# A change to a kernel

A Trainium2 kernel in raw Bass. Each change is traced through the code before it is run; then its result is given, and at the end why.

## The inputs

From the reference program:

~~~python
kernel_name = 'mk_xattn_ffn_d1_seqx_r8_2c93f0'
~~~

The reference program's inputs, by name, type and shape:

~~~text
x: float32 [16, 128, 256]
ctx_512: float32 [16, 128, 64]
L0_xattn_Wc: float32 [256, 256]
L0_xattn_bc: float32 [256]
L0_ffn_W1: float32 [1024, 256]
L0_ffn_b1: float32 [1024]
L0_ffn_W2: float32 [256, 1024]
L0_ffn_b2: float32 [256]
L0_ffn_s_act1: float32 [1]
L0_ffn_s_act2: float32 [1]
~~~

## The kernel

This version passes the check below. Parts that the changes do not touch are left out, as marked.

~~~python
import concourse.bass as bass
from concourse import mybir
from contextlib import ExitStack
def xattn_ffn(nc, x, ctx_512, Wc, bc, W1, b1, W2, b2, s_act1, s_act2, out):
    f32, bf16 = mybir.dt.float32, mybir.dt.bfloat16
    RMAX = bass.bass_isa.ReduceOp.max
    ALU, ACT, AX = mybir.AluOpType, mybir.ActivationFunctionType, mybir.AxisListType
    NB, S, D = x.shape
    DK = ctx_512.shape[2]
    F = W1.shape[0]
    H, G = 16, 4
    HD = D // H
    HG = H // G
    NH = H + G
    W = D + DK
    COMBO = 6
    KR = COMBO * HD
    KM = KR + 2
    DH = D // 128
    NF = F // 128
    RING = 4
    LAST = 4
    NG = 4
    BG = NB // NG
    TG = BG * S
    EPS = 1e-5
    MAGIC = 1.5 * 2.0 ** 23
    QMAX, QMIN, UMAX = 7.0, -8.0, 15.0
    IMAX = 2.0 ** 22
    es = ExitStack()
    with es:
        def sb(name, shape, dt):
            return es.enter_context(nc.sbuf_tensor(name, shape, dt))
        def sem(name):
            return es.enter_context(nc.semaphore(name))
        X = sb("X", [S, NB, D], f32)
        QK = sb("QK", [S, NB + 1, W], f32)
        X1 = sb("X1", [S, NB, D], f32)
        Y = sb("Y", [S, NB, D], bf16)
        PARTS = sb("PARTS", [S, 2, NH, COMBO, HD], bf16)
        REST = sb("REST", [S, 2, W], f32)
        QS = sb("QS", [KM, RING, H, S], bf16)
        KS = sb("KS", [KM, RING, G, S], bf16)
        NMAX = sb("NMAX", [S, 2, H], f32)
        NMP = sb("NMP", [S, 2, 2 * H], bf16)
        NMT = sb("NMT", [2 * H, 2, S], bf16)
        V1 = sb("V1", [S, 2, G, 32], f32)
        PR = sb("PR", [S, 2, G, HG * S], f32)
        OT = sb("OT", [128, HG * S], f32)
        RSUM = sb("RSUM", [S, H], f32)
        ON = sb("ON", [S, G, HG, HD], f32)
        ONT = sb("ONT", [128, DH, S], f32)
# ... lines 53 to 61 left out
        YA = sb("YA", [S, 2, D], f32)
        YB = sb("YB", [S, 2, D], f32)
        HALF = sb("HALF", [S, NB], f32)
        IDF = sb("IDF", [128, 128], f32)
        IDB = sb("IDB", [128, 128], bf16)
        MAG = sb("MAG", [128, 1], f32)
        BC = sb("BC", [S, D], f32)
        B2 = sb("B2", [S, D], f32)
        B2Q = sb("B2Q", [S, D], f32)
        B1 = sb("B1", [128, NF], f32)
        B1Q = sb("B1Q", [128, NF], f32)
        SA = sb("SA", [128, 2], f32)
        SC = sb("SC", [128, 16], f32)
        WCR = sb("WCR", [128, DH, D], f32)
        WCT = sb("WCT", [128, DH, D], f32)
        W1R = sb("W1R", [128, NF, D], f32)
        W2R = sb("W2R", [128, DH, F], f32)
        W1Q = sb("W1Q", [128, NF, D], bf16)
        W2Q = sb("W2Q", [128, DH, F], bf16)
        W1T = sb("W1T", [128, DH, F], bf16)
        W2T = sb("W2T", [128, NF, D], bf16)
        YT = sb("YT", [128, 2, DH, TG], bf16)
        HF = sb("HF", [128, 2, TG], f32)
        HM = sb("HM", [128, 2, TG], f32)
        HQ = sb("HQ", [128, 2, NF, TG], bf16)
        OUT = sb("OUT", [S, 2, BG, D], f32)
        TB1 = sb("TB1", [128, NF], f32)
        TB2 = sb("TB2", [S, D], f32)
        AMAX = sb("AMAX", [128, 2], f32)
        EPST = sb("EPST", [128, 1], f32)
        WARM = sb("WARM", [128, 1], f32)
        def bank(name):
            return es.enter_context(nc.psum_tensor(name, [128, 512], f32))
        P_MAX = [bank("P_MAX0"), bank("P_MAX1")]
        P_EXP = [bank("P_EXP0"), bank("P_EXP1")]
        P_QT = bank("P_QT")
        P_KT = bank("P_KT")
        P_AT = bank("P_AT")
        P_PJ = bank("P_PJ")
        P_H = [P_MAX[0], P_MAX[1], P_EXP[0]]
        P_O = [P_AT, P_PJ]
        P_YT = P_QT
        def as_bf16(t):
            return t[:, :].bitcast(bf16)
        x_in = [sem(f"x_in{c}") for c in range(5)]
        ctx_in = [sem(f"ctx_in{c}") for c in range(2)]
        bc_in, wc_in, w1_in, w2_in, small_in = sem("bc_in"), sem("wc_in"), sem("w1_in"), sem("w2_in"), sem("small_in")
        zeroed, consts_ready = sem("zeroed"), sem("consts_ready")
        ones_done = sem("ones_done")
        st1_done, mv1_done, ve1_done, rs1_done, q_done = (sem(n) for n in ("st1_done", "mv1_done", "ve1_done", "rs1_done", "q_done"))
        part1_done, rest_done, part2_done, part3_done = (sem(n) for n in ("part1_done", "rest_done", "part2_done", "part3_done"))
        xb_done, v1_done = sem("xb_done"), sem("v1_done")
        qt_done, qs0_done, qs1_done = sem("qt_done"), sem("qs0_done"), sem("qs1_done")
        kt_done, ks_done = sem("kt_done"), sem("ks_done")
        smax_done, max_done, nmp1_done, nmp2_done = sem("smax_done"), sem("max_done"), sem("nmp1_done"), sem("nmp2_done")
        nmt_done, nmts_done = sem("nmt_done"), sem("nmts_done")
        nm_row = [sem("nm_row0"), sem("nm_row1")]
        sexp_done, exp_done, at_done, ats_done = sem("sexp_done"), sem("exp_done"), sem("at_done"), sem("ats_done")
# ... lines 120 to 122 left out
        ya_done, yb_done, y_done = sem("ya_done"), sem("yb_done"), sem("y_done")
        wct_done, wcts_done = sem("wct_done"), sem("wcts_done")
        amax_done, amaxall_done, scales = sem("amax_done"), sem("amaxall_done"), sem("scales")
        wm_done, wq_done, wt_done, wts_done = sem("wm_done"), sem("wq_done"), sem("wt_done"), sem("wts_done")
        x1b_done, warm_done = sem("x1b_done"), sem("warm_done")
        yt_done, yts_done, h_done, relu_done, hm_done, hq_done = (sem(n) for n in ("yt_done", "yts_done", "h_done", "relu_done", "hm_done", "hq_done"))
        o_done, res_done = sem("o_done"), sem("res_done")
        out_sent = [sem("out_sent0"), sem("out_sent1")]
        CH = [(0, 1), (1, 4), (4, 8), (8, 12), (12, 16)]
        CC = [(0, 4), (4, 16)]
        AMX, AMA, RMX, SW, S1SW, RS1SW, CH_, S2SW, RS2SW, RSA1, RSA2 = 0, 1, 2, 4, 6, 7, 8, 9, 10, 11, 12
        QH, KH = slice(0, H), slice(H, NH)
        QSLOTS = {1: (QH, slice(0, 3)), 2: (QH, slice(3, 5)), 3: (QH, slice(5, 6))}
        KSLOTS = {1: (KH, slice(1, 6, 2)), 2: (KH, slice(0, 5, 4)), 3: (KH, slice(2, 3))}
        def static(b):
            return isinstance(b, int)
        def there(b, first=0, last=NB - 1):
            return not static(b) or first <= b <= last
        def wait(eng, s, value):
            if not static(value) or value > 0:
                eng.wait_ge(s, value)
        def pipeline(eng, step, head=None):
            head = head or (lambda it, u: None)
            for it in range(LAST):
                head(it, it)
                step(it, it)
            head(LAST, 0)
            with eng.Fori(LAST // RING, NB // RING) as k:
                for u in range(RING):
                    step(k * RING + u, u)
                    head(k * RING + u + 1, (u + 1) % RING)
            for it in range(NB, NB + LAST):
                step(it, it % RING)
                head(it + 1, (it + 1) % RING)
        def nm_rows(it, u, lag):
            return (it - u) * 16 + 32 * ((u - lag) // 2 + 1)
        block = es.enter_context(nc.Block())
        @block.sync
        def _(sp):
            def load_x(c):
                a, b = CH[c]
                sp.dma_start(X[:, a:b, :], x[a:b].rearrange("b s d -> s b d")).then_inc(x_in[c], 16)
            def load_ctx(c):
                a, b = CC[c]
                sp.dma_start(QK[:, a:b, D:W], ctx_512[a:b].rearrange("b s d -> s b d")).then_inc(ctx_in[c], 16)
            load_x(0)
            load_ctx(0)
            load_x(1)
            sp.dma_start(BC[:, :], bc.rearrange("(a n) -> a n", a=1).to_broadcast([S, D])).then_inc(bc_in, 16)
            load_x(2)
            sp.dma_start(WCR[:, :, :], Wc.rearrange("(j p) k -> p j k", p=128)).then_inc(wc_in, 16)
            load_ctx(1)
            load_x(3)
            sp.dma_start(W1R[:, :, :], W1.rearrange("(j p) k -> p j k", p=128)).then_inc(w1_in, 16)
            load_x(4)
            sp.dma_start(W2R[:, :, :], W2.rearrange("(j p) k -> p j k", p=128)).then_inc(w2_in, 16)
            with nc.allow_non_contiguous_dma(reason="1024 biases, one to a partition and tile"):
                sp.dma_start(B1[:, :], b1.rearrange("(j p) -> p j", p=128)).then_inc(small_in, 16)
            sp.dma_start(B2[:, :], b2.rearrange("(a n) -> a n", a=1).to_broadcast([S, D])).then_inc(small_in, 16)
            sp.dma_start(SA[:, 0:1], s_act1.rearrange("(a n) -> a n", a=1).to_broadcast([128, 1])).then_inc(small_in, 16)
            sp.dma_start(SA[:, 1:2], s_act2.rearrange("(a n) -> a n", a=1).to_broadcast([128, 1])).then_inc(small_in, 16)
            def step(it, u):
                b, r = it - 2, (u - 2) % RING
                if there(b):
                    sp.wait_ge(nmts_done, b + 1)
                    for part in range(2):
                        sp.dma_start(QS[KR + part:KR + part + 1, r, :, :],
                                     NMT[part * H:part * H + H, r % 2, :]).then_inc(nm_row[r % 2], 16)
            pipeline(sp, step)
            for n in range(NG):
                sp.wait_ge(res_done, BG * (n + 1))
                sp.dma_start(out[n * BG:(n + 1) * BG].rearrange("b s d -> s b d"),
                             OUT[:, n % 2, :, :]).then_inc(out_sent[n % 2], 16)
            sp.wait_ge(out_sent[0], 16 * (NG // 2))
            sp.wait_ge(out_sent[1], 16 * (NG // 2))
        @block.gpsimd
        def _(pool):
# ... lines 200 to 205 left out
            for t in (IDF, IDB):
                pool.affine_select(out=t[:, :], in_=t[:, :], compare_op=ALU.not_equal, fill=1.0, base=0,
                                   pattern=[[-1, 128]], channel_multiplier=1).then_inc(consts_ready, 1)
            def rstd1(c):
                a, b = CH[c]
                pool.wait_ge(mv1_done, b)
                pool.tensor_scalar(VE1[:, a:b], MV1[:, a:b, 1], EPS, float(HD), ALU.add, ALU.mult).then_inc(ve1_done, 1)
                pool.wait_ge(ve1_done, c + 1)
                pool.tensor_tensor(RS1[:, a:b], VE1[:, a:b], HALF[:, a:b], ALU.pow).then_inc(rs1_done, 1)
            rstd1(0)
            pool.memset(V1[:, :, :, HD:32], 0.0).then_inc(zeroed, 1)
            pool.wait_ge(zeroed, 5)
            pool.memset(V1[:, :, :, HD:HD + 1], 1.0).then_inc(v1_done, 1)
            rstd1(1)
            def rest(b, r):
                pool.wait_ge(part1_done, 2 * (b + 1))
                wait(pool, part3_done, 2 * (b - 1))
                pool.tensor_tensor(REST[:, r % 2, :].rearrange("p (h d) -> p h d", d=HD),
                                   QK[:, b, :].rearrange("p (h d) -> p h d", d=HD),
                                   PARTS[:, r % 2, :, 1, :], ALU.subtract).then_inc(rest_done, 1)
            def part3(b, r):
                pool.wait_ge(part2_done, 2 * (b + 1))
                rest_ = REST[:, r % 2, :].rearrange("p (h d) -> p h d", d=HD)
                for hs, slot in QSLOTS[3], KSLOTS[3]:
                    pool.tensor_tensor(PARTS[:, r % 2, hs, slot, :], rest_[:, hs, :].unsqueeze(2), PARTS[:, r % 2, hs, 4:5, :],
                                       ALU.subtract).then_inc(part3_done, 1)
            rest(0, 0)
            part3(0, 0)
            pool.wait_ge(bc_in, 16)
            def step(it, u):
                if static(it) and it + 2 < len(CH):
                    rstd1(it + 2)
                if static(it) and it == NB:
                    pool.wait_ge(amax_done, 2)
                    pool.partition_all_reduce(AMAX[:, :], SC[:, AMX:AMX + 2], 128, RMAX).then_inc(amaxall_done, 2)
                if there(it + 1, 0, NB):
                    rest(it + 1, (u + 1) % RING)
                if there(it):
                    pool.wait_ge(q_done, it + 1)
                    pool.tensor_tensor(X[:, it, :], X[:, it, :], BC[:, :], ALU.add).then_inc(xb_done, 1)
                if there(it - 2):
                    b, r = it - 2, (u - 2) % RING
                    wait(pool, at_done, b - 1)
                    pool.wait_ge(ctx_in[0 if static(b) and b < CC[0][1] else 1], 16)
                    pool.tensor_copy(V1[:, r % 2, :, 0:HD],
                                     QK[:, b, D:W].rearrange("p (g d) -> p g d", g=G)).then_inc(v1_done, 1)
                if there(it + 1, 0, NB):
                    part3(it + 1, (u + 1) % RING)
                if there(it - 4):
                    b, r = it - 4, (u - 4) % RING
                    pool.wait_ge(mv2_done, b + 1)
                    pool.tensor_tensor(VE2[:, r:r + 1], MV2[:, r, 1:2], EPST[:, :], ALU.add).then_inc(ve2_done, 1)
                    pool.wait_ge(ve2_done, b + 1)
                    pool.tensor_tensor(RS2[:, r:r + 1], VE2[:, r:r + 1], HALF[:, 0:1], ALU.pow).then_inc(rs2_done, 1)
                    if static(b) and b == 0:
                        pool.wait_ge(scales, 1)
                    pool.wait_ge(rs2_done, b + 1)
                    pool.tensor_tensor(RQ2[:, r:r + 1], RS2[:, r:r + 1], SC[:, RSA1:RSA1 + 1], ALU.mult).then_inc(rq2_done, 1)
# ... lines 264 to 269 left out
        def _(dve):
            vec = nc.vector
            vec.memset(KS[KR:KM, :, :, :], 1.0).then_inc(ones_done, 1)
            def stats1(c):
                a, b = CH[c]
                dve.wait_ge(x_in[c], 16)
                for i in range(a, b):
                    vec.bn_stats(ST1[:, i, :], X[:, i, :]).then_inc(st1_done, 1)
                for i in range(a, b):
                    dve.wait_ge(st1_done, i + 1)
                    vec.bn_aggr(MV1[:, i, :], ST1[:, i, :]).then_inc(mv1_done, 1)
            def norm1(c):
                a, b = CH[c]
                dve.wait_ge(rs1_done, c + 1)
                for i in range(a, b):
                    vec.tensor_scalar(QK[:, i, 0:D], X[:, i, :], MV1[:, i, 0:1], RS1[:, i:i + 1],
                                      ALU.subtract, ALU.mult).then_inc(q_done, 1)
            def small(ins, n):
                ins.then_inc(scales, 1)
                dve.wait_ge(scales, n)
            stats1(0)
            stats1(1)
            norm1(0)
            norm1(1)
            dve.wait_ge(small_in, 64)
            small(vec.reciprocal(SC[:, RSA1:RSA1 + 2], SA[:, 0:2]), 1)
            dve.wait_ge(wct_done, 1)
            vec.tensor_copy(WCT[:, :, :], P_PJ[:, :].rearrange("p (j n) -> p j n", j=DH)).then_inc(wcts_done, 1)
            def row_max(b, r, g):
                i = b * HG + g
                dve.wait_ge(smax_done, i + 1)
                if g == 0:
                    wait(dve, nmp2_done, b - 1)
                vec.tensor_reduce(NMAX[:, r % 2, g * HG:(g + 1) * HG],
                                  P_MAX[g % 2][:, :].rearrange("p (h t) -> p h t", t=S),
                                  AX.X, ALU.max, negate=True).then_inc(max_done, 1)
            def round_any(dst, src, n):
                small(vec.tensor_scalar(dst[0], src, IMAX, -IMAX, ALU.min, ALU.max), n)
                small(vec.tensor_tensor(dst[1], src, dst[0], ALU.subtract), n + 1)
                small(vec.tensor_scalar(dst[0], dst[0], MAGIC, MAGIC, ALU.add, ALU.subtract), n + 2)
                small(vec.tensor_tensor(dst[1], dst[1], dst[0], ALU.add), n + 3)
            def head(it, u):
                if there(it - 4):
                    b = it - 4
# ... lines 314 to 332 left out
            def step(it, u):
# ... lines 334 to 342 left out
                if there(it):
                    dve.wait_ge(kt_done, it + 1)
                    wait(dve, sexp_done, G * (it - RING + 1))
                    vec.tensor_copy(KS[0:KR, r, :, :], as_bf16(P_KT)[0:KR, 0:G * S].rearrange("p (g t) -> p g t", t=S)).then_inc(ks_done, 1)
                if there(it - 4):
                    b, r = it - 4, (u - 4) % RING
                    dve.wait_ge(proj_done, b + 1)
                    dve.wait_ge(xb_done, b + 1)
                    vec.tensor_tensor(X1[:, b, :], P_PJ[:, D:2 * D], X[:, b, :], ALU.add).then_inc(x1_done, 1)
                    dve.wait_ge(x1_done, b + 1)
                if there(it - 1):
                    row_max(it - 1, (u - 1) % RING, 2)
                if there(it - 4):
                    b, r = it - 4, (u - 4) % RING
                    vec.bn_stats(ST2[:, r, :], X1[:, b, :]).then_inc(st2_done, 1)
                    if not (static(it) and it == LAST):
                        wait(dve, y_done, b - RING + 1) if static(b) else None
                    dve.wait_ge(st2_done, b + 1)
                if there(it - 1):
                    row_max(it - 1, (u - 1) % RING, 3)
# ... lines 363 to 370 left out
                    vec.tensor_tensor(NMP[:, r % 2, H:2 * H], NMAX[:, r % 2, :], NMP[:, r % 2, 0:H],
                                      ALU.subtract).then_inc(nmp2_done, 1)
                if static(it):
                    if it + 2 < len(CH):
                        stats1(it + 2)
                        norm1(it + 2)
                    if it == 3:
                        vec.memset(QK[:, NB, :], 0.0).then_inc(q_done, 1)
                    if it == 1:
                        dve.wait_ge(w1_in, 16)
                        vec.tensor_reduce(SC[:, AMX:AMX + 1], W1R[:, :, :], AX.XY, ALU.max,
                                          apply_absolute_value=True).then_inc(amax_done, 1)
                    if it == 3:
                        dve.wait_ge(w2_in, 16)
                        vec.tensor_reduce(SC[:, AMX + 1:AMX + 2], W2R[:, :, :], AX.XY, ALU.max,
                                          apply_absolute_value=True).then_inc(amax_done, 1)
                    if it == NB:
                        weight_scales()
                    if it == NB + 1:
                        biases()
                    if it in (NB + 1, NB + 2):
                        w = it - NB - 1
                        dve.wait_ge(wm_done, w + 1)
                        src, dst = ((W1R, W1Q), (W2R, W2Q))[w]
                        vec.tensor_scalar(dst[:, :, :], src[:, :, :], MAGIC, 1.0, ALU.subtract, ALU.mult).then_inc(wq_done, 1)
            def weight_scales():
                dve.wait_ge(amaxall_done, 2)
                small(vec.reciprocal(SC[:, RMX:RMX + 2], AMAX[:, :]), 2)
                small(vec.tensor_scalar(SC[:, RMX:RMX + 2], SC[:, RMX:RMX + 2], QMAX, 1.0, ALU.mult, ALU.mult), 3)
                small(vec.tensor_scalar(SC[:, SW:SW + 2], AMAX[:, :], 1.0 / QMAX, 1.0, ALU.mult, ALU.mult), 4)
                small(vec.tensor_tensor(SC[:, S1SW:S1SW + 1], SA[:, 0:1], SC[:, SW:SW + 1], ALU.mult), 5)
                small(vec.tensor_tensor(SC[:, S2SW:S2SW + 1], SA[:, 1:2], SC[:, SW + 1:SW + 2], ALU.mult), 6)
                small(vec.reciprocal(SC[:, RS1SW:RS1SW + 1], SC[:, S1SW:S1SW + 1]), 7)
                small(vec.reciprocal(SC[:, RS2SW:RS2SW + 1], SC[:, S2SW:S2SW + 1]), 8)
                small(vec.tensor_tensor(SC[:, CH_:CH_ + 1], SC[:, S1SW:S1SW + 1], SC[:, RSA2:RSA2 + 1], ALU.mult), 9)
            def biases():
                small(vec.tensor_scalar(B1[:, :], B1[:, :], SC[:, RS1SW:RS1SW + 1], 1.0, ALU.mult, ALU.mult), 10)
                round_any((TB1[:, :], B1Q[:, :]), B1[:, :], 11)
                small(vec.tensor_scalar(B1Q[:, :], B1Q[:, :], 2.0 ** 31, -2.0 ** 31, ALU.min, ALU.max), 15)
                small(vec.tensor_scalar(B1Q[:, :], B1Q[:, :], SC[:, CH_:CH_ + 1], 1.0, ALU.mult, ALU.mult), 16)
                small(vec.tensor_scalar(B2[:, :], B2[:, :], SC[:, RS2SW:RS2SW + 1], 1.0, ALU.mult, ALU.mult), 17)
                round_any((TB2[:, :], B2Q[:, :]), B2[:, :], 18)
                small(vec.tensor_scalar(B2Q[:, :], B2Q[:, :], 2.0 ** 31, -2.0 ** 31, ALU.min, ALU.max), 22)
                small(vec.tensor_scalar(B2Q[:, :], B2Q[:, :], SC[:, S2SW:S2SW + 1], 1.0, ALU.mult, ALU.mult), 23)
            pipeline(dve, step, head)
            def quantise(n, f):
                i = n * NF + f
                dve.wait_ge(relu_done, i + 1)
                wait(dve, hq_done, i - 1)
                vec.tensor_scalar(HM[:, i % 2, :], HF[:, i % 2, :], UMAX, MAGIC, ALU.min, ALU.add).then_inc(hm_done, 1)
                dve.wait_ge(hm_done, i + 1)
                if f == 0:
                    wait(dve, o_done, BG * (n - 1))
                vec.tensor_scalar(HQ[:, n % 2, f, :], HM[:, i % 2, :], MAGIC, 1.0, ALU.subtract, ALU.mult).then_inc(hq_done, 1)
            def result(n, s):
                b = n * BG + s
                dve.wait_ge(o_done, b + 1)
                dve.wait_ge(x1b_done, b + 1)
                if s == 0 and n >= 2:
                    dve.wait_ge(out_sent[n % 2], 16 * (n // 2))
                vec.scalar_tensor_tensor(out=OUT[:, n % 2, s, :], in0=P_O[s % 2][:, 0:D], scalar=SC[:, S2SW:S2SW + 1],
                                         in1=X1[:, b, :], op0=ALU.mult, op1=ALU.add).then_inc(res_done, 1)
            for n in range(NG + 1):
                for f in range(NF):
                    if n < NG:
                        quantise(n, f)
                    if n >= 1 and f % 2 == 1:
                        result(n - 1, f // 2)
        @block.scalar
        def _(act):
            sc = nc.scalar
            def part1(b, r):
                act.wait_ge(q_done, b + 1)
                act.wait_ge(ctx_in[0 if static(b) and b < CC[0][1] else 1], 16)
                wait(act, qt_done, 2 * (b - 1))
                wait(act, kt_done, b - 1)
                spread(QK[:, b, :], r, 1, part1_done)
            def spread(value, r, part, done):
                value = value.rearrange("p (h d) -> p h d", d=HD)
                for hs, slots in QSLOTS[part], KSLOTS[part]:
                    to = PARTS[:, r % 2, hs, slots, :]
                    sc.copy(to, value[:, hs, :].unsqueeze(2).to_broadcast(list(to.shape))).then_inc(done, 1)
            def part2(b, r):
                act.wait_ge(rest_done, b + 1)
                spread(REST[:, r % 2, :], r, 2, part2_done)
            def exps(b, r, gs):
                for g in gs:
                    act.wait_ge(sexp_done, G * b + g + 1)
                    if g == 0:
                        wait(act, at_done, b - 1)
                    sc.activation(PR[:, r % 2, g, :], P_EXP[g % 2][:, :], ACT.Exp).then_inc(exp_done, 1)
# ... lines 462 to 465 left out
            def step(it, u):
                if there(it - 4):
                    b = it - 4
                    act.wait_ge(at_done, b + 1)
                    wait(act, back_done, b)
                    sc.copy(OT[:, :], P_AT[:, :]).then_inc(ats_done, 1)
                if there(it - 3):
                    exps(it - 3, (u - 3) % RING, (0, 1))
                if there(it - 2):
                    b, r = it - 2, (u - 2) % RING
                    act.wait_ge(nmt_done, b + 1)
                    wait(act, nm_row[r % 2], nm_rows(it, u, 4))
                    sc.copy(NMT[:, r % 2, :], as_bf16(P_KT)[0:2 * H, 0:S]).then_inc(nmts_done, 1)
                if there(it + 1, 0, NB):
                    part1(it + 1, (u + 1) % RING)
                if there(it - 3):
                    exps(it - 3, (u - 3) % RING, (2, 3))
                if there(it - 4):
                    b = it - 4
                    act.wait_ge(ont_done, b + 1)
                    wait(act, proj_done, b)
                    sc.copy(ONT[:, :, :], P_PJ[:, 0:D].rearrange("p (j s) -> p j s", j=DH)).then_inc(onts_done, 1)
                if there(it + 1, 0, NB):
                    part2(it + 1, (u + 1) % RING)
                if there(it):
                    r = u % RING
                    act.wait_ge(qt_done, 2 * it + 2)
                    wait(act, sexp_done, G * (it - RING + 1))
                    sc.copy(QS[0:KR, r, H // 2:H, :],
                            as_bf16(P_QT)[0:KR, :].rearrange("p (h s) -> p h s", s=S)).then_inc(qs1_done, 1)
                if static(it) and it in (NB, NB + 1):
                    w = it - NB
                    act.wait_ge(scales, 9)
                    t = (W1R, W2R)[w]
                    sc.activation(t[:, :, :], t[:, :, :], ACT.Identity, bias=MAG[:, 0:1],
                                  scale=SC[:, RMX + w:RMX + w + 1]).then_inc(wm_done, 1)
            pipeline(act, step)
            for w in range(2):
                for j in range(2):
                    i = 2 * w + j
                    act.wait_ge(wt_done, i + 1)
                    src = as_bf16(P_MAX[j])[:, :]
                    if w == 0:
                        sc.copy(W1T[:, j, :], src).then_inc(wts_done, 1)
                    else:
                        sc.copy(W2T[:, j * NF // 2:(j + 1) * NF // 2, :],
                                src.rearrange("p (f k) -> p f k", k=D)).then_inc(wts_done, 1)
            def turned(n):
                act.wait_ge(yt_done, n + 1)
                wait(act, h_done, NF * (n - 1))
                sc.copy(YT[:, n % 2, :, :], as_bf16(P_YT)[:, :].rearrange("p (j s) -> p j s", j=DH)).then_inc(yts_done, 1)
            turned(0)
            act.wait_ge(scales, 23)
            for n in range(NG):
                for f in range(NF):
                    i = n * NF + f
                    act.wait_ge(h_done, i + 1)
                    wait(act, hm_done, i - 1)
                    sc.activation(HF[:, i % 2, :], P_H[i % 3][:, :], ACT.Relu, bias=B1Q[:, f:f + 1],
                                  scale=SC[:, CH_:CH_ + 1]).then_inc(relu_done, 1)
                    if f == 4 and n + 1 < NG:
                        turned(n + 1)
        @block.tensor
        def _(pe):
            mm, tr = nc.tensor.matmul, nc.tensor.transpose
            def q_turn(b, r, half):
                for j in range(H // 2):
                    last = tr(as_bf16(P_QT)[0:KR, j * S:(j + 1) * S],
                              PARTS[:, r % 2, half * (H // 2) + j, :, :].rearrange("p c d -> p (c d)"), IDB[:, :])
                last.then_inc(qt_done, 1)
            def k_turn(b, r):
                for g in range(G):
                    last = tr(as_bf16(P_KT)[0:KR, g * S:(g + 1) * S],
                              PARTS[:, r % 2, H + g, :, :].rearrange("p c d -> p (c d)"), IDB[:, :])
                last.then_inc(kt_done, 1)
            def scores_max(b, r, g):
                i = HG * b + g
                wait(pe, max_done, i - 1)
                for hh in range(HG):
                    last = mm(P_MAX[g % 2][:, hh * S:(hh + 1) * S], QS[0:KR, r, g * HG + hh, :], KS[0:KR, r, g, :],
                              start=True, stop=True)
                last.then_inc(smax_done, 1)
            def scores_exp(b, r, g):
                i = HG * b + g
                wait(pe, exp_done, i - 1)
                mm(P_EXP[g % 2][:, :], KS[:, r, g, :], QS[:, r, g * HG:(g + 1) * HG, :],
                   start=True, stop=True).then_inc(sexp_done, 1)
            pe.wait_ge(consts_ready, 3)
            pe.wait_ge(wc_in, 16)
            for j in range(DH):
                for m in range(DH):
                    last = tr(P_PJ[:, j * D + m * 128:j * D + (m + 1) * 128], WCR[:, m, j * 128:(j + 1) * 128], IDF[:, :])
            last.then_inc(wct_done, 1)
            def step(it, u):
                b1_, b2_, b3_, b4_ = (it - l for l in (1, 2, 3, 4))
                r1, r2, r3, r4 = ((u - l) % RING for l in (1, 2, 3, 4))
# ... lines 562 to 567 left out
                if there(b4_):
                    pe.wait_ge(ats_done, b4_ + 1)
                    for hh in range(HG):
                        last = tr(P_AT[:, hh * S:(hh + 1) * S], OT[:, hh * S:(hh + 1) * S], IDF[:, :])
                    last.then_inc(back_done, 1)
                if there(b1_):
                    pe.wait_ge(ks_done, b1_ + 1)
# ... lines 575 to 588 left out
                if there(b4_):
                    pe.wait_ge(on_done, b4_ + 1)
                    wait(pe, x1_done, b4_)
                    if static(b4_) and b4_ == 0:
                        pe.wait_ge(wcts_done, 1)
                    on = ON[:, :, :, :].rearrange("p g h d -> p (g h d)")
                    for j in range(DH):
                        last = tr(P_PJ[:, j * S:(j + 1) * S], on[:, j * 128:(j + 1) * 128], IDF[:, :])
                    last.then_inc(ont_done, 1)
                if there(it):
                    wait(pe, nmts_done, it - 1)
                    k_turn(it, u)
                    pe.wait_ge(qs0_done, it + 1)
                    q_turn(it, u, 1)
                if there(b4_):
                    pe.wait_ge(onts_done, b4_ + 1)
                    for j in range(DH):
                        last = mm(P_PJ[:, D:2 * D], ONT[:, j, :], WCT[:, j, :], start=(j == 0), stop=(j == DH - 1))
                    last.then_inc(proj_done, 1)
                if there(b1_):
                    pe.wait_ge(qs1_done, b1_ + 1)
                    for g in (2, 3):
                        scores_max(b1_, r1, g)
                if there(b3_):
                    pe.wait_ge(exp_done, G * (b3_ + 1))
                    pe.wait_ge(v1_done, b3_ + 2)
                    wait(pe, on_done, b3_)
                    for g in range(G):
                        last = mm(P_AT[32 * g:32 * (g + 1), :], V1[:, r3 % 2, g, :], PR[:, r3 % 2, g, :],
                                  start=True, stop=True, tile_position=(0, 32 * g))
                    last.then_inc(at_done, 1)
                if static(it) and it in (NB + 2, NB + 3):
                    weights(it - NB - 2)
            def weights(w):
                pe.wait_ge(wq_done, w + 1)
                for j in range(2):
                    wait(pe, wts_done, 2 * w + j - 1)
                    if w == 0:
                        pe.wait_ge(max_done, HG * NB)
                    for m in range(NF):
                        if w == 0:
                            src = W1Q[:, m, j * 128:(j + 1) * 128]
                        else:
                            f, dh = j * NF // 2 + m // DH, m % DH
                            src = W2Q[:, dh, f * 128:(f + 1) * 128]
                        last = tr(as_bf16(P_MAX[j])[:, m * 128:(m + 1) * 128], src, IDB[:, :])
                    last.then_inc(wt_done, 1)
            pipeline(pe, step)
            def turn(n):
                pe.wait_ge(y_done, BG * (n + 1))
                wait(pe, yts_done, n)
                for j in range(DH):
                    for s in range(BG):
                        last = tr(as_bf16(P_YT)[:, (j * BG + s) * S:(j * BG + s + 1) * S],
                                  Y[:, n * BG + s, j * 128:(j + 1) * 128], IDB[:, :])
                last.then_inc(yt_done, 1)
            def hidden(n, f):
                i = n * NF + f
                wait(pe, relu_done, i - 2)
                for j in range(DH):
                    last = mm(P_H[i % 3][:, :], W1T[:, j, f * 128:(f + 1) * 128], YT[:, n % 2, j, :],
                              start=(j == 0), stop=(j == DH - 1))
                last.then_inc(h_done, 1)
            def output(n, s):
                b = n * BG + s
                wait(pe, res_done, b - 1)
                for f in range(NF):
                    if s == 0:
                        pe.wait_ge(hq_done, n * NF + f + 1)
                    last = mm(P_O[s % 2][:, 0:D], HQ[:, n % 2, f, s * S:(s + 1) * S], W2T[:, f, :],
                              start=(f == 0), stop=(f == NF - 1))
                last.then_inc(o_done, 1)
            pe.wait_ge(qs1_done, NB)
            turn(0)
            pe.wait_ge(wts_done, 4)
            pe.wait_ge(exp_done, G * NB)
            pe.wait_ge(x1_done, NB)
            for n in range(NG + 1):
                if n < NG:
                    pe.wait_ge(yts_done, n + 1)
                for f in range(NF):
                    if n < NG:
                        hidden(n, f)
                    if f == 2 and n + 1 < NG:
                        turn(n + 1)
# ... lines 674 to 676 left out
_INS = ['x', 'ctx_512', 'L0_xattn_Wc', 'L0_xattn_bc', 'L0_ffn_W1', 'L0_ffn_b1', 'L0_ffn_W2', 'L0_ffn_b2',
        'L0_ffn_s_act1', 'L0_ffn_s_act2']
def kernel(**inputs):
# ... lines 680 to 685 left out
    for name in _INS:
        a = _np.ascontiguousarray(inputs[name])
        arrays[f"in_{name}"] = a
        args.append(nc.dram_tensor(f"in_{name}", a.shape, _mybir.dt.from_np(a.dtype), kind="ExternalInput").ap())
    out = nc.dram_tensor("out_x", inputs['x'].shape, _mybir.dt.float32, kind="ExternalOutput").ap()
# ... lines 691 to 694 left out
~~~

## The check

Each version is built for the chip and then run in the instruction-level simulator with its race detector on. The run must end, and the outputs must be finite and agree with the reference within bounds. A version can fail by a data race, a semaphore race, a deadlock, NaN or inf, wrong values, a read of memory that it has not written, or a refusal by the build. The simulator fills memory that was never written with NaN and refuses most reads of bytes that still belong to an earlier tile.

## Change 1, to the kernel above

~~~diff
--- before.py
+++ after.py
@@ -18,6 +18,7 @@
     KM = KR + 2
     DH = D // 128
     NF = F // 128
+    AR = 2
     RING = 4
     LAST = 4
     NG = 4
@@ -98,14 +99,15 @@
         P_KT = bank("P_KT")
         P_AT = bank("P_AT")
         P_PJ = bank("P_PJ")
-        P_H = [P_MAX[0], P_MAX[1], P_EXP[0]]
+        P_W = [P_PJ, P_QT, P_MAX[0], P_MAX[1]]
+        P_H = [P_MAX[0], P_MAX[1], P_KT]
         P_O = [P_AT, P_PJ]
         P_YT = P_QT
         def as_bf16(t):
             return t[:, :].bitcast(bf16)
         x_in = [sem(f"x_in{c}") for c in range(5)]
         ctx_in = [sem(f"ctx_in{c}") for c in range(2)]
-        bc_in, wc_in, w1_in, w2_in, small_in = sem("bc_in"), sem("wc_in"), sem("w1_in"), sem("w2_in"), sem("small_in")
+        bc_in, wc_in, w1_in, w2_in, sa_in, bias_in = (sem(n) for n in ("bc_in", "wc_in", "w1_in", "w2_in", "sa_in", "bias_in"))
         zeroed, consts_ready = sem("zeroed"), sem("consts_ready")
         ones_done = sem("ones_done")
         st1_done, mv1_done, ve1_done, rs1_done, q_done = (sem(n) for n in ("st1_done", "mv1_done", "ve1_done", "rs1_done", "q_done"))
@@ -128,6 +130,7 @@
         yt_done, yts_done, h_done, relu_done, hm_done, hq_done = (sem(n) for n in ("yt_done", "yts_done", "h_done", "relu_done", "hm_done", "hq_done"))
         o_done, res_done = sem("o_done"), sem("res_done")
         out_sent = [sem("out_sent0"), sem("out_sent1")]
+        AHEAD = {NB + 1: (0, 1), NB + 2: (2, 3, 4), NB + 3: (5, 6, 7)}
         CH = [(0, 1), (1, 4), (4, 8), (8, 12), (12, 16)]
         CC = [(0, 4), (4, 16)]
         AMX, AMA, RMX, SW, S1SW, RS1SW, CH_, S2SW, RS2SW, RSA1, RSA2 = 0, 1, 2, 4, 6, 7, 8, 9, 10, 11, 12
@@ -168,19 +171,19 @@
             load_x(0)
             load_ctx(0)
             load_x(1)
+            load_x(2)
+            sp.dma_start(W1R[:, :, :], W1.rearrange("(j p) k -> p j k", p=128)).then_inc(w1_in, 16)
             sp.dma_start(BC[:, :], bc.rearrange("(a n) -> a n", a=1).to_broadcast([S, D])).then_inc(bc_in, 16)
-            load_x(2)
+            sp.dma_start(SA[:, 0:1], s_act1.rearrange("(a n) -> a n", a=1).to_broadcast([128, 1])).then_inc(sa_in, 16)
+            sp.dma_start(SA[:, 1:2], s_act2.rearrange("(a n) -> a n", a=1).to_broadcast([128, 1])).then_inc(sa_in, 16)
+            load_x(3)
+            sp.dma_start(W2R[:, :, :], W2.rearrange("(j p) k -> p j k", p=128)).then_inc(w2_in, 16)
+            load_ctx(1)
+            load_x(4)
             sp.dma_start(WCR[:, :, :], Wc.rearrange("(j p) k -> p j k", p=128)).then_inc(wc_in, 16)
-            load_ctx(1)
-            load_x(3)
-            sp.dma_start(W1R[:, :, :], W1.rearrange("(j p) k -> p j k", p=128)).then_inc(w1_in, 16)
-            load_x(4)
-            sp.dma_start(W2R[:, :, :], W2.rearrange("(j p) k -> p j k", p=128)).then_inc(w2_in, 16)
+            sp.dma_start(B2[:, :], b2.rearrange("(a n) -> a n", a=1).to_broadcast([S, D])).then_inc(bias_in, 16)
             with nc.allow_non_contiguous_dma(reason="1024 biases, one to a partition and tile"):
-                sp.dma_start(B1[:, :], b1.rearrange("(j p) -> p j", p=128)).then_inc(small_in, 16)
-            sp.dma_start(B2[:, :], b2.rearrange("(a n) -> a n", a=1).to_broadcast([S, D])).then_inc(small_in, 16)
-            sp.dma_start(SA[:, 0:1], s_act1.rearrange("(a n) -> a n", a=1).to_broadcast([128, 1])).then_inc(small_in, 16)
-            sp.dma_start(SA[:, 1:2], s_act2.rearrange("(a n) -> a n", a=1).to_broadcast([128, 1])).then_inc(small_in, 16)
+                sp.dma_start(B1[:, :], b1.rearrange("(j p) -> p j", p=128)).then_inc(bias_in, 16)
             def step(it, u):
                 b, r = it - 2, (u - 2) % RING
                 if there(b):
@@ -216,7 +219,6 @@
             pool.memset(V1[:, :, :, HD:32], 0.0).then_inc(zeroed, 1)
             pool.wait_ge(zeroed, 5)
             pool.memset(V1[:, :, :, HD:HD + 1], 1.0).then_inc(v1_done, 1)
-            rstd1(1)
             def rest(b, r):
                 pool.wait_ge(part1_done, 2 * (b + 1))
                 wait(pool, part3_done, 2 * (b - 1))
@@ -230,12 +232,13 @@
                     pool.tensor_tensor(PARTS[:, r % 2, hs, slot, :], rest_[:, hs, :].unsqueeze(2), PARTS[:, r % 2, hs, 4:5, :],
                                        ALU.subtract).then_inc(part3_done, 1)
             rest(0, 0)
+            rstd1(1)
             part3(0, 0)
             pool.wait_ge(bc_in, 16)
             def step(it, u):
                 if static(it) and it + 2 < len(CH):
                     rstd1(it + 2)
-                if static(it) and it == NB:
+                if static(it) and it == AR:
                     pool.wait_ge(amax_done, 2)
                     pool.partition_all_reduce(AMAX[:, :], SC[:, AMX:AMX + 2], 128, RMAX).then_inc(amaxall_done, 2)
                 if there(it + 1, 0, NB):
@@ -288,13 +291,9 @@
                 ins.then_inc(scales, 1)
                 dve.wait_ge(scales, n)
             stats1(0)
+            norm1(0)
             stats1(1)
-            norm1(0)
             norm1(1)
-            dve.wait_ge(small_in, 64)
-            small(vec.reciprocal(SC[:, RSA1:RSA1 + 2], SA[:, 0:2]), 1)
-            dve.wait_ge(wct_done, 1)
-            vec.tensor_copy(WCT[:, :, :], P_PJ[:, :].rearrange("p (j n) -> p j n", j=DH)).then_inc(wcts_done, 1)
             def row_max(b, r, g):
                 i = b * HG + g
                 dve.wait_ge(smax_done, i + 1)
@@ -355,8 +354,6 @@
                 if there(it - 4):
                     b, r = it - 4, (u - 4) % RING
                     vec.bn_stats(ST2[:, r, :], X1[:, b, :]).then_inc(st2_done, 1)
-                    if not (static(it) and it == LAST):
-                        wait(dve, y_done, b - RING + 1) if static(b) else None
                     dve.wait_ge(st2_done, b + 1)
                 if there(it - 1):
                     row_max(it - 1, (u - 1) % RING, 3)
@@ -371,28 +368,46 @@
                     vec.tensor_tensor(NMP[:, r % 2, H:2 * H], NMAX[:, r % 2, :], NMP[:, r % 2, 0:H],
                                       ALU.subtract).then_inc(nmp2_done, 1)
                 if static(it):
-                    if it + 2 < len(CH):
+                    if 1 <= it <= 3:
+                        norm1(it + 1)
+                    if it <= 2:
                         stats1(it + 2)
-                        norm1(it + 2)
                     if it == 3:
                         vec.memset(QK[:, NB, :], 0.0).then_inc(q_done, 1)
+                    if it == 0:
+                        dve.wait_ge(sa_in, 32)
+                        small(vec.reciprocal(SC[:, RSA1:RSA1 + 2], SA[:, 0:2]), 1)
+                    if it in (0, 1):
+                        dve.wait_ge((w1_in, w2_in)[it], 16)
+                        vec.tensor_reduce(SC[:, AMX + it:AMX + it + 1], (W1R, W2R)[it][:, :, :], AX.XY, ALU.max,
+                                          apply_absolute_value=True).then_inc(amax_done, 1)
                     if it == 1:
-                        dve.wait_ge(w1_in, 16)
-                        vec.tensor_reduce(SC[:, AMX:AMX + 1], W1R[:, :, :], AX.XY, ALU.max,
-                                          apply_absolute_value=True).then_inc(amax_done, 1)
-                    if it == 3:
-                        dve.wait_ge(w2_in, 16)
-                        vec.tensor_reduce(SC[:, AMX + 1:AMX + 2], W2R[:, :, :], AX.XY, ALU.max,
-                                          apply_absolute_value=True).then_inc(amax_done, 1)
-                    if it == NB:
+                        dve.wait_ge(wct_done, 1)
+                        vec.tensor_copy(WCT[:, :, :], P_PJ[:, :].rearrange("p (j n) -> p j n", j=DH)).then_inc(wcts_done, 1)
+                    if it == AR:
                         weight_scales()
-                    if it == NB + 1:
-                        biases()
-                    if it in (NB + 1, NB + 2):
-                        w = it - NB - 1
+                    if it in (3, NB):
+                        w = int(it == NB)
                         dve.wait_ge(wm_done, w + 1)
                         src, dst = ((W1R, W1Q), (W2R, W2Q))[w]
                         vec.tensor_scalar(dst[:, :, :], src[:, :, :], MAGIC, 1.0, ALU.subtract, ALU.mult).then_inc(wq_done, 1)
+                    if it == 3:
+                        w_out(0)
+                    if it == NB:
+                        biases()
+                        w_out(1)
+                    for f in AHEAD.get(it, ()):
+                        quantise(0, f)
+            def w_out(w):
+                for j in range(2):
+                    i = 2 * w + j
+                    dve.wait_ge(wt_done, i + 1)
+                    src = as_bf16(P_W[i])[:, :]
+                    if w == 0:
+                        vec.tensor_copy(W1T[:, j, :], src).then_inc(wts_done, 1)
+                    else:
+                        vec.tensor_copy(W2T[:, j * NF // 2:(j + 1) * NF // 2, :],
+                                        src.rearrange("p (f k) -> p f k", k=D)).then_inc(wts_done, 1)
             def weight_scales():
                 dve.wait_ge(amaxall_done, 2)
                 small(vec.reciprocal(SC[:, RMX:RMX + 2], AMAX[:, :]), 2)
@@ -412,7 +427,6 @@
                 round_any((TB2[:, :], B2Q[:, :]), B2[:, :], 18)
                 small(vec.tensor_scalar(B2Q[:, :], B2Q[:, :], 2.0 ** 31, -2.0 ** 31, ALU.min, ALU.max), 22)
                 small(vec.tensor_scalar(B2Q[:, :], B2Q[:, :], SC[:, S2SW:S2SW + 1], 1.0, ALU.mult, ALU.mult), 23)
-            pipeline(dve, step, head)
             def quantise(n, f):
                 i = n * NF + f
                 dve.wait_ge(relu_done, i + 1)
@@ -430,9 +444,10 @@
                     dve.wait_ge(out_sent[n % 2], 16 * (n // 2))
                 vec.scalar_tensor_tensor(out=OUT[:, n % 2, s, :], in0=P_O[s % 2][:, 0:D], scalar=SC[:, S2SW:S2SW + 1],
                                          in1=X1[:, b, :], op0=ALU.mult, op1=ALU.add).then_inc(res_done, 1)
+            pipeline(dve, step, head)
             for n in range(NG + 1):
                 for f in range(NF):
-                    if n < NG:
+                    if (n or f > max(AHEAD[NB + LAST - 1])) and n < NG:
                         quantise(n, f)
                     if n >= 1 and f % 2 == 1:
                         result(n - 1, f // 2)
@@ -478,6 +493,9 @@
                     sc.copy(NMT[:, r % 2, :], as_bf16(P_KT)[0:2 * H, 0:S]).then_inc(nmts_done, 1)
                 if there(it + 1, 0, NB):
                     part1(it + 1, (u + 1) % RING)
+                if static(it):
+                    for f in AHEAD.get(it, ())[:1]:
+                        relu(0, f)
                 if there(it - 3):
                     exps(it - 3, (u - 3) % RING, (2, 3))
                 if there(it - 4):
@@ -493,36 +511,34 @@
                     wait(act, sexp_done, G * (it - RING + 1))
                     sc.copy(QS[0:KR, r, H // 2:H, :],
                             as_bf16(P_QT)[0:KR, :].rearrange("p (h s) -> p h s", s=S)).then_inc(qs1_done, 1)
-                if static(it) and it in (NB, NB + 1):
-                    w = it - NB
+                if static(it) and it in (AR, AR + 1):
+                    w = it - AR
                     act.wait_ge(scales, 9)
                     t = (W1R, W2R)[w]
                     sc.activation(t[:, :, :], t[:, :, :], ACT.Identity, bias=MAG[:, 0:1],
                                   scale=SC[:, RMX + w:RMX + w + 1]).then_inc(wm_done, 1)
-            pipeline(act, step)
-            for w in range(2):
-                for j in range(2):
-                    i = 2 * w + j
-                    act.wait_ge(wt_done, i + 1)
-                    src = as_bf16(P_MAX[j])[:, :]
-                    if w == 0:
-                        sc.copy(W1T[:, j, :], src).then_inc(wts_done, 1)
-                    else:
-                        sc.copy(W2T[:, j * NF // 2:(j + 1) * NF // 2, :],
-                                src.rearrange("p (f k) -> p f k", k=D)).then_inc(wts_done, 1)
+                if static(it) and it == NB:
+                    turned(0)
+                if static(it):
+                    for f in AHEAD.get(it, ())[1:]:
+                        relu(0, f)
             def turned(n):
                 act.wait_ge(yt_done, n + 1)
                 wait(act, h_done, NF * (n - 1))
                 sc.copy(YT[:, n % 2, :, :], as_bf16(P_YT)[:, :].rearrange("p (j s) -> p j s", j=DH)).then_inc(yts_done, 1)
-            turned(0)
-            act.wait_ge(scales, 23)
+            def relu(n, f):
+                i = n * NF + f
+                act.wait_ge(h_done, i + 1)
+                if i == 0:
+                    act.wait_ge(scales, 23)
+                wait(act, hm_done, i - 1)
+                sc.activation(HF[:, i % 2, :], P_H[i % 3][:, :], ACT.Relu, bias=B1Q[:, f:f + 1],
+                              scale=SC[:, CH_:CH_ + 1]).then_inc(relu_done, 1)
+            pipeline(act, step)
             for n in range(NG):
                 for f in range(NF):
-                    i = n * NF + f
-                    act.wait_ge(h_done, i + 1)
-                    wait(act, hm_done, i - 1)
-                    sc.activation(HF[:, i % 2, :], P_H[i % 3][:, :], ACT.Relu, bias=B1Q[:, f:f + 1],
-                                  scale=SC[:, CH_:CH_ + 1]).then_inc(relu_done, 1)
+                    if n or f > max(AHEAD[NB + LAST - 1]):
+                        relu(n, f)
                     if f == 4 and n + 1 < NG:
                         turned(n + 1)
         @block.tensor
@@ -551,11 +567,6 @@
                 mm(P_EXP[g % 2][:, :], KS[:, r, g, :], QS[:, r, g * HG:(g + 1) * HG, :],
                    start=True, stop=True).then_inc(sexp_done, 1)
             pe.wait_ge(consts_ready, 3)
-            pe.wait_ge(wc_in, 16)
-            for j in range(DH):
-                for m in range(DH):
-                    last = tr(P_PJ[:, j * D + m * 128:j * D + (m + 1) * 128], WCR[:, m, j * 128:(j + 1) * 128], IDF[:, :])
-            last.then_inc(wct_done, 1)
             def step(it, u):
                 b1_, b2_, b3_, b4_ = (it - l for l in (1, 2, 3, 4))
                 r1, r2, r3, r4 = ((u - l) % RING for l in (1, 2, 3, 4))
@@ -595,6 +606,9 @@
                     for j in range(DH):
                         last = tr(P_PJ[:, j * S:(j + 1) * S], on[:, j * 128:(j + 1) * 128], IDF[:, :])
                     last.then_inc(ont_done, 1)
+                if static(it):
+                    for f in AHEAD.get(it, ())[:1]:
+                        hidden(0, f)
                 if there(it):
                     wait(pe, nmts_done, it - 1)
                     k_turn(it, u)
@@ -617,13 +631,29 @@
                         last = mm(P_AT[32 * g:32 * (g + 1), :], V1[:, r3 % 2, g, :], PR[:, r3 % 2, g, :],
                                   start=True, stop=True, tile_position=(0, 32 * g))
                     last.then_inc(at_done, 1)
-                if static(it) and it in (NB + 2, NB + 3):
-                    weights(it - NB - 2)
+                if static(it) and it == 1:
+                    pe.wait_ge(wc_in, 16)
+                    for j in range(DH):
+                        for m in range(DH):
+                            last = tr(P_PJ[:, j * D + m * 128:j * D + (m + 1) * 128],
+                                      WCR[:, m, j * 128:(j + 1) * 128], IDF[:, :])
+                    last.then_inc(wct_done, 1)
+                if static(it) and it == NB:
+                    turn(0)
+                if static(it) and it in (3, NB):
+                    weights(int(it == NB))
+                if static(it) and it == 3:
+                    pe.wait_ge(wts_done, 2)
+                if static(it):
+                    for f in AHEAD.get(it, ())[1:]:
+                        hidden(0, f)
             def weights(w):
                 pe.wait_ge(wq_done, w + 1)
                 for j in range(2):
-                    wait(pe, wts_done, 2 * w + j - 1)
                     if w == 0:
+                        pe.wait_ge(wcts_done, 1)
+                        pe.wait_ge(qs1_done, 4)
+                    else:
                         pe.wait_ge(max_done, HG * NB)
                     for m in range(NF):
                         if w == 0:
@@ -631,12 +661,13 @@
                         else:
                             f, dh = j * NF // 2 + m // DH, m % DH
                             src = W2Q[:, dh, f * 128:(f + 1) * 128]
-                        last = tr(as_bf16(P_MAX[j])[:, m * 128:(m + 1) * 128], src, IDB[:, :])
+                        last = tr(as_bf16(P_W[2 * w + j])[:, m * 128:(m + 1) * 128], src, IDB[:, :])
                     last.then_inc(wt_done, 1)
-            pipeline(pe, step)
             def turn(n):
                 pe.wait_ge(y_done, BG * (n + 1))
                 wait(pe, yts_done, n)
+                if n == 0:
+                    pe.wait_ge(qs1_done, NB)
                 for j in range(DH):
                     for s in range(BG):
                         last = tr(as_bf16(P_YT)[:, (j * BG + s) * S:(j * BG + s + 1) * S],
@@ -645,6 +676,11 @@
             def hidden(n, f):
                 i = n * NF + f
                 wait(pe, relu_done, i - 2)
+                if i == 0:
+                    pe.wait_ge(yts_done, 1)
+                    pe.wait_ge(wts_done, 4)
+                if i == 2:
+                    pe.wait_ge(nmts_done, NB)
                 for j in range(DH):
                     last = mm(P_H[i % 3][:, :], W1T[:, j, f * 128:(f + 1) * 128], YT[:, n % 2, j, :],
                               start=(j == 0), stop=(j == DH - 1))
@@ -658,16 +694,13 @@
                     last = mm(P_O[s % 2][:, 0:D], HQ[:, n % 2, f, s * S:(s + 1) * S], W2T[:, f, :],
                               start=(f == 0), stop=(f == NF - 1))
                 last.then_inc(o_done, 1)
-            pe.wait_ge(qs1_done, NB)
-            turn(0)
-            pe.wait_ge(wts_done, 4)
-            pe.wait_ge(exp_done, G * NB)
+            pipeline(pe, step)
             pe.wait_ge(x1_done, NB)
             for n in range(NG + 1):
                 if n < NG:
                     pe.wait_ge(yts_done, n + 1)
                 for f in range(NF):
-                    if n < NG:
+                    if (n or f > max(AHEAD[NB + LAST - 1])) and n < NG:
                         hidden(n, f)
                     if f == 2 and n + 1 < NG:
                         turn(n + 1)
~~~

### Trace

1. The diff, in order.
   - `AR = 2` is new. `P_W = [P_PJ, P_QT, P_MAX[0], P_MAX[1]]` holds the weight transposes. `P_H[2]` moves from `P_EXP[0]` to `P_KT`.
   - `small_in` is split into `sa_in` and `bias_in`. `AHEAD` covers steps 17, 18 and 19.
   - SP loads are reordered. SA increments `sa_in`; B2 and B1 increment `bias_in` and come last.
   - Pool: `rstd1(1)` moves after `rest(0, 0)`; the all-reduce moves from step 16 to step 2.
   - DVE: `norm1(0)` comes earlier; the `small_in` wait, reciprocal and WCT copy leave the prologue. The `y_done` wait goes. In the step, norm1/stats1 shift, and the amax, WCT, scales, wq, `w_out`, `biases` and `quantise(0, f)` work is rescheduled.
   - ACT: wm moves to steps 2 and 3, `turned(0)` to step 16, and `relu` goes into steps 17 to 19. The W1T/W2T copies go to DVE.
   - PE: the Wc transposes move to step 1, `weights` to steps 3 and 16, `turn(0)` to step 16, `hidden(0, f)` to steps 17 to 19. Several tail waits move or go.

2. Norm chain. `stats1(2)` runs in DVE step 0, Pool `rstd1(2)` in step 0 waits `mv1_done` 8, and `norm1(2)` runs in DVE step 1. `stats1(3)` comes in step 1, `rstd1(3)` in Pool step 1, `norm1(3)` in DVE step 2. `stats1(4)` comes in step 2, `rstd1(4)` in Pool step 2, `norm1(4)` in step 3. Does ACT need a `q_done` too early? `part1(4)` in ACT step 3 wants `q_done` 5, which DVE step 1 gives. The memset of `QK[:, NB, :]` follows `norm1(4)` in step 3, so count 17 still comes last.

3. Prologue. Pool `rest(0, 0)` waits `part1_done` 2, which needs only `norm1(0)`. `rstd1(1)` then waits `mv1_done` 4, from `stats1(1)`, which DVE runs after `norm1(0)`. DVE `norm1(1)` waits `rs1_done` 2. No cycle.

4. Scales. DVE amax increments come in steps 0 and 1. Pool step 2 waits `amax_done` 2, and DVE `weight_scales` at the end of step 2 waits `amaxall_done` 2. Pool's `rstd1(4)` ahead of it needs `stats1(4)`, which precedes `weight_scales` in DVE step 2. The count runs 1 (reciprocal, behind `dve.wait_ge(sa_in, 32)`), 2 to 9, then 10 to 23. ACT at the end of step 2 waits `scales` 9 and gives `wm_done` 1; DVE step 3 waits for it. The W1R and W2R rewrites follow both reductions. Closed.

5. WCT. PE at the end of step 1 waits `wc_in`, writes P_PJ, gives `wct_done`. DVE step 1 copies and gives `wcts_done`. PE's step 1 wants row maxima of batch 0, which DVE produces before its `wct_done` wait. The first reader of WCT is at step 4, behind `pe.wait_ge(wcts_done, 1)`.

6. `weights(0)` at the end of PE step 3 writes P_PJ and P_QT. P_PJ was last read by the WCT copy (`wcts_done` 1); P_QT by the ACT copy of batch 3 (`qs1_done` 4). The second half-turn of batch 3 was itself behind `qs0_done` 4, so DVE's read of P_QT is also finished. PE then waits `wts_done` 2 before step 4 writes either bank. DVE `w_out(0)` waits `wt_done` 1 and 2, and needs nothing PE does later. ACT's `qs1` copy in step 3 stands before its wm activation. Closed.

7. Step 16. `turn(0)` waits `y_done` 4 and `qs1_done` 16; P_QT is free. `weights(1)` waits `wq_done` 2, met by `wm_done` 2 from ACT step 3, and `max_done` 64, from DVE's row maxima of batch 15 earlier in step 16. DVE then runs wq, `biases()` and `w_out(1)`. No cycle.

8. AHEAD steps. `hidden(0, 0)` waits `yts_done` 1 and `wts_done` 4. `relu(0, 0)` waits `h_done` 1 and `scales` 23. `hidden(0, 2)` writes P_KT behind `nmts_done` 16, the last ACT read of that bank. `relu(0, 4)` waits `hm_done` 3, from `quantise(0, 2)` at the end of DVE step 18, whose needs from ACT precede `relu(0, 3)`. `relu(0, 5)` waits `hm_done` 4, given by `quantise(0, 3)` in step 18. With f up to 7 done ahead, the tail skips all of n = 0 and counts match. PE's handling of lines 562 to 567 and 575 to 588 is left out; nothing printed makes a cycle. Names such as `quantise`, `relu`, `w_out` and `hidden` are defined before `pipeline(...)` is called.

9. Bias loads. The writes are `sp.dma_start(B2[:, :], ...).then_inc(bias_in, 16)` and `sp.dma_start(B1[:, :], ...).then_inc(bias_in, 16)`. Who waits on `bias_in`? Formerly `dve.wait_ge(small_in, 64)` covered all four small loads. It is removed, and its replacement `dve.wait_ge(sa_in, 32)` covers SA only. `biases()` still opens with `small(vec.tensor_scalar(B1[:, :], B1[:, :], SC[:, RS1SW:RS1SW + 1], ...), 10)`; its body is outside every changed line. No hunk adds a wait on `bias_in`, and the left-out lines are unchanged ones from a kernel in which that name did not exist. So `bias_in` is incremented to 32 and never waited on.

10. Does another wait order it by transitivity? DVE waits on `w1_in`, `w2_in`, `x_in` and, through PE, `wc_in`. All belong to DMAs issued before B2 and B1. The later `nm_row` DMAs on the SP queue have their own semaphores. "DMA: Bandwidth & Descriptors" in the Trainium skill states that completion is not FIFO per issuing engine and that only the full semaphore count shows a DMA's data landed. So nothing orders the B1 and B2 writes with DVE's read and in-place rewrite of B1, nor with the same operations on B2. In time the loads have probably landed long before step 16, so values would come out right, but the accesses remain unordered.

11. Removed waits elsewhere. The `y_done` wait on DVE was reached only in static tail steps, and the `Fori` steps reuse the same ring slots without it, so no slot reuse depends on it. The tail `exp_done` wait went with `P_EXP[0]` leaving `P_H`. `x1_done` still guards P_AT and P_PJ before `output`.

12. Weighing. No deadlock, refusal or value fault is found in the printed lines. The one fault is certain on every schedule: DVE reads and writes B1 and B2 with no wait on their DMAs. With the race detector on, the forecast is a data race between the B1 load (or the B2 load) and `biases()`.

Verdict before the run: it fails with a data race (chance of passing: 4 in 100).

### Result

The version passed the check.

## Why change 1 passed

A near version failed with a data race:

~~~text
PsumBankConflict: PSUM bank conflict (core 0): DVE READ(P_QT) and the earlier PE WRITE(P_QT) both use PSUM bank 4, partitions 0-31, and nothing orders them: the earlier instruction is PE instruction #177 and engine DVE is only synchronized with PE instructions through #158.
Prior Instruction I-1991 :  PE Matmult out=[dt.bfloat16@P_QT_set+384:[[1024, 96], [1, 128]]] in=[dt.bfloat16@IDB_set:[[128, 128], [1, 128]], dt.bfloat16@PARTS_set+288:[[3840, 128], [1, 96]]] start_tensor_calc=True stop_tensor_calc=True is_transpose=True tile_size=(128, 128) tile_position=(0, 0) 
[cut]
~~~

From that version to this one:

~~~diff
--- before.py
+++ after.py
@@ -643,4 +643,6 @@
                 if static(it) and it in (3, NB):
                     weights(int(it == NB))
+                if static(it) and it == 3:
+                    pe.wait_ge(wts_done, 2)
                 if static(it):
                     for f in AHEAD.get(it, ())[1:]:
~~~

The easiest place to break is `weights(0)` at the end of step 3. It puts W1 transposes into `P_W[0]` and `P_W[1]`, that is P_PJ and P_QT, and DVE empties them in `w_out(0)`. Step 4 turns new Q parts into P_QT. Its printed wait `pe.wait_ge(qs0_done, it + 1)` stands only before the second half-turn, and no printed wait keeps the first half-turn behind `w_out(0)`. The added `pe.wait_ge(wts_done, 2)` does: both DVE copies have finished before PE goes on.

The near version lacks only that line. Its message names a PE transpose of `PARTS_set+288`, 96 wide, into `P_QT_set+384`. That is head 3 (3 × 96 and 3 × 128) of an even batch, so likely the first-half `q_turn` of batch 4. The DVE read is likely the copy of `P_W[1]`. DVE was synchronized with PE only through #158, while the write was #177. The rule, two engines on one bank with nothing ordering them, comes from the message. The PSUM page says such an overlap raises PSUM_COLLISION.

B1 and B2 have no printed wait on `bias_in`. The pass likely means that the checker lets the full counts of later DMAs on SP's queue cover the earlier loads: ACT waits on `nm_row` for later SP DMAs, and DVE in step 16 is behind ACT. The DMA page denies FIFO completion per issuing engine, but says that each engine's increment lands only after every earlier write from that SDMA engine; the pass alone settles nothing for the chip.

The trace in hindsight. Step 10 went wrong. It said "The later `nm_row` DMAs on the SP queue have their own semaphores" and stopped, taking only a DMA's own count as proof that it landed. The printed code has the chain: `wait(act, nm_row[r % 2], nm_rows(it, u, 4))` gives 224 at step 16, for row DMAs issued after B1 and B2. ACT's later increments reach DVE through `onts_done` and `proj_done`. That chain orders B1 and B2 only if the full counts of the later row DMAs also cover the earlier loads, which the result suggests the checker accepts. Step 12 then called the race certain on every schedule, which no step had shown. Step 9 was right that `bias_in` is never waited on, and the passing version still has no such wait.

Step 6 was right and named the deciding wait, yet step 12 did not weigh it as the riskiest access. Step 3 is slightly off: `part1` also waits `ctx_in[0]`, not only `norm1(0)`; no cycle follows.

To carry over. When a transpose borrows PSUM banks from a running pipeline, check that the owner's next write waits for the borrower's last read. When a load loses its own wait, follow waits on later DMAs of the same queue before forecasting a reported race, and check that those DMAs run on every SDMA engine that carried the load.
